# A change to a kernel

A Trainium2 kernel in raw Bass. Each change is traced through the code before it is run; then its result is given, and at the end why.

## The inputs

From the reference program:

~~~python
kernel_name = 'mk_adaln_attn_ffn_d1_seqx_r8_04c0f9'
~~~

The reference program's inputs, by name, type and shape:

~~~text
x: float32 [8, 128, 128]
itok_B_0_63: int32 [8]
condB_zX: float32 [8]
condB_zY: float32 [8]
condB_zR: float32 [8]
L0_cond_W: float32 [64, 128, 128]
L0_cond_b: float32 [64, 128]
L0_attn_Wq: float32 [128, 128]
L0_attn_bq: float32 [128]
L0_attn_Wk: float32 [128, 128]
L0_attn_bk: float32 [128]
L0_attn_Wv: float32 [128, 128]
L0_attn_bv: float32 [128]
L0_attn_Wo: float32 [128, 128]
L0_attn_bo: float32 [128]
L0_attn_Wq_lsr: float32 [16, 8, 32]
L0_attn_Wk_lsr: float32 [16, 8, 32]
L0_ffn_Wg: float32 [128, 8]
L0_ffn_W1: float32 [8, 128, 256]
L0_ffn_W2: float32 [8, 128, 256]
L0_ffn_W3: float32 [8, 256, 128]
~~~

## The kernel

This version passes the check below. Parts that the changes do not touch are left out, as marked.

~~~python
import concourse.bass as bass
from concourse import mybir
from contextlib import ExitStack
def adaln_attention_reaction_moe(
    nc: bass.Bass,
    x: bass.AP,
    category: bass.AP,
    coef_x: bass.AP,
    coef_y: bass.AP,
    coef_r: bass.AP,
    cond_w: bass.AP,
    cond_b: bass.AP,
# ... lines 13 to 27 left out
):
# ... lines 29 to 36 left out
    B, T, D = x.shape
    CATS = cond_w.shape[0]
    H, DH, RANK = wq_lsr.shape
    E, _, HID = w1.shape
    PAIRS = B // 2
    HALF = B // 2
    QR = 4
# ... lines 44 to 49 stand in the diff
    ctx = ExitStack()
    with ctx:
        def sb(name, shape, dt=F32):
            return ctx.enter_context(nc.sbuf_tensor(name, shape, dt))
        def pb(name):
# ... lines 55 to 60 stand in the diff
        proj_w = sb("proj_w", [128, 3, D])
        wk_nat = sb("wk_nat", [128, D])
        lsr_nat = sb("lsr_nat", [128, 2, RANK])
        cols_in = sb("cols_in", [128, 3])
        bo_rows = sb("bo_rows", [T, D])
        cat_row = sb("cat_row", [1, B], I32)
        cat_i = sb("cat_i", [CATS, B], I32)
        coef_rows = sb("coef_rows", [T, 3, B])
        w_gate_sb = sb("w_gate_sb", [D, E])
# ... lines 70 to 72 left out
        ident_b = sb("ident_b", [128, 128], BF16)
        causal_b = sb("causal_b", [T, QC, T], BF16)
        head_rows = sb("head_rows", [128, H])
# ... lines 76 to 82 left out
        fold = sb("fold", [128, 128])
        wkT = sb("wkT", [D, 128])
        bk_fold = sb("bk_fold", [128, 1])
        cat_f = sb("cat_f", [CATS, B])
        onehot = sb("onehot", [CATS, B])
        cond_bias = sb("cond_bias", [D, B])
# ... lines 89 to 101 stand in the diff
        probs = sb("probs", [T, 2, QC, T])
        row_sum = sb("row_sum", [T, 2, QC, QR])
        inv_sum = sb("inv_sum", [T, 2 * H])
        probsT = sb("probsT", [T, 2, QC, T])
# ... lines 106 to 124 left out
        pick = sb("pick", [T, 2, 2, E])
        gates = sb("gates", [T, 2, E])
        tanh_u = sb("tanh_u", [128, 2, 2 * T])
        silu_u = sb("silu_u", [128, 2, 2 * T])
# ... lines 129 to 134 stand in the diff
        ps_y = [pb("ps_y0"), pb("ps_y1")]
        ps_m = pb("ps_m")
        in_x = [sem("in_x0"), sem("in_x1")]
        in_cat = sem("in_cat")
# ... lines 139 to 144 stand in the diff
        in_rows = sem("in_rows")
        in_coef = sem("in_coef")
        in_gate = sem("in_gate")
# ... lines 148 to 151 left out
        c_heads = sem("c_heads")
# ... lines 153 to 161 left out
        wk_mm = sem("wk_mm")
# ... lines 163 to 173 left out
        hT_mm = sem("hT_mm")
        hT_cp = sem("hT_cp")
        q_mm = sem("q_mm")
        q_cp = sem("q_cp")
        k_mm = sem("k_mm")
# ... lines 179 to 187 stand in the diff
        pT_done = sem("pT_done")
        pT_cp = sem("pT_cp")
        av_done = sem("av_done")
        yraw_cp = sem("yraw_cp")
        inv_done = sem("inv_done")
# ... lines 193 to 207 left out
        duT_cp = sem("duT_cp")
# ... lines 209 to 211 left out
        top_done = sem("top_done")
# ... lines 213 to 224 left out
        acc_done = sem("acc_done")
        out_done = sem("out_done")
# ... lines 227 to 250 stand in the diff
            pool.memset(stencil[:, :], 0.0).then_inc(c_stencil, 1)
            pool.iota(part_i[:, :], pattern=[[0, 1]], base=0, channel_multiplier=1).then_inc(c_iota, 1)
            pool.iota(expert_i[:, :], pattern=[[1, E]], base=0, channel_multiplier=0).then_inc(c_iota, 1)
            pool.wait_ge(c_id, 1)
            pool.affine_select(out=ident[:, :], in_=ident[:, :], compare_op=ALU.not_equal, fill=1.0,
                               base=0, pattern=[[-1, 128]], channel_multiplier=1).then_inc(c_id, 1)
            pool.wait_ge(c_heads, 1)
            pool.affine_select(out=head_rows[:, :], in_=head_rows[:, :], compare_op=ALU.is_ge, fill=0.0,
                               base=0, pattern=[[-DH, H]], channel_multiplier=1).then_inc(c_heads, 1)
# ... lines 260 to 265 stand in the diff
            for n, (first, size, base, value) in enumerate(
                    [(0, T, 0, -2.0), (0, T, 1, 1.0), (0, T, -1, 1.0), (0, 1, -1, 2.0), (T - 1, 1, 2 - T, 2.0)]):
                pool.wait_ge(c_stencil, n + 1)
# ... lines 269 to 325 stand in the diff
                                                accum_out=row_sum[:, g // QR, c, g % QR:g % QR + 1])
                last.then_inc(exp_done, 1)
# ... lines 328 to 334 stand in the diff
            def copy_yT(p):
                act.wait_ge(yT_mm, p + 1)
                nc.scalar.activation(yT[:, :, :], ps_m[:, 0:2 * T].rearrange("h (b i) -> h b i", b=2), ACT.Identity,
                                     bias=cols_in[:, 2:3]).then_inc(yT_cp, 1)
            def reaction(p):
                act.wait_ge(x1_done, p + 1)
                act.wait_ge(coef_staged, p + 1)
                for b in range(2):
                    last = nc.scalar.activation(react[:, b, :], x1[:, b, 1:D + 1], ACT.Identity,
                                                scale=coef_p[:, 2, b:b + 1], bias=coef_p[:, 3, b:b + 1])
                last.then_inc(react_done, 1)
            def copy_duT(p):
                act.wait_ge(duT_mm, p + 1)
                nc.scalar.activation(duT[:, :, :], ps_m[:, 0:2 * T].rearrange("d (b s) -> d b s", b=2), ACT.Copy)\
                    .then_inc(duT_cp, 1)
            def tanh_slot(f, s):
                act.wait_ge(uv_done, SLOTS * f + s + 1)
                nc.scalar.activation(tanh_u[:, s % 2, :], ps_uv[s % 2][:, 0:2 * T], ACT.Tanh, scale=0.5)\
                    .then_inc(tanh_done, 1)
            def tanh_gap(f):
                act.wait_ge(gap_done, f + 1)
# ... lines 356 to 373 stand in the diff
                    act.wait_ge(in_w12[1], 16)
                nc.scalar.activation(w12_hi[:, :, 2 * q:2 * q + 2, :], w12_nat[:, :, 2 * q:2 * q + 2, :], ACT.Copy)\
                    .then_inc(hi_done, 1)
            act.wait_ge(lsr_tr, 1)
            nc.scalar.activation(lsrT[:, :, :], ps_s[1][0:RANK, 0:256].rearrange("r (i h) -> r i h", i=2), ACT.Copy)\
                .then_inc(lsr_cp, 1)
# ... lines 380 to 413 stand in the diff
                    tanh_gap(PAIRS - 1)
        @block.vector
        def _(dve):
            def row_max(p, g):
# ... lines 418 to 434 stand in the diff
            def invert_sums(p):
                dve.wait_ge(exp_done, GROUPS * (p + 1))
                nc.vector.reciprocal(inv_sum[:, :], row_sum[:, :, :, :].rearrange("i b c r -> i (b c r)"))\
                    .then_inc(inv_done, 1)
            def norm_y(p):
                dve.wait_ge(ytr_done, p + 1)
                dve.wait_ge(inv_done, p + 1)
                nc.vector.tensor_tensor(
                    y_nat[:, :, :].rearrange("i b (h d) -> i (b h) d", h=H),
                    ps_m[:, 0:2 * D].rearrange("i (n d) -> i n d", d=DH),
                    inv_sum[:, :].rearrange("i (n a) -> i n a", a=1).to_broadcast([T, 2 * H, DH]),
                    ALU.mult).then_inc(ynorm_done, 1)
            def first_residual(p):
                dve.wait_ge(o_done, p + 1)
# ... lines 449 to 455 stand in the diff
                dve.wait_ge(x1_done, p + 1)
                nc.vector.tensor_copy(x1[:, :, 0:D + 2:D + 1], x1[:, :, 2:D:D - 3]).then_inc(x1_edges, 1)
            def diffuse(p):
# ... lines 459 to 463 left out
                for b in range(2):
                    nc.vector.scalar_tensor_tensor(du_part[:, b, :], side_sum[:, b, :], coef_p[:, 0, b:b + 1],
                                                   react_x[:, b, :], ALU.mult, ALU.add).then_inc(dup_done, 1)
                dve.wait_ge(lap_done, p + 1)
                for b in range(2):
                    dve.wait_ge(dup_done, 2 * p + b + 1)
                    last = nc.vector.scalar_tensor_tensor(du[:, b, :], ps_m[:, D * b:D * b + D],
                                                          coef_p[:, 1, b:b + 1], du_part[:, b, :],
# ... lines 472 to 478 stand in the diff
                nc.vector.tensor_copy(duT_hi[:, :], flat).then_inc(duh_cp, 1)
                dve.wait_ge(duh_cp, p + 1)
                nc.vector.tensor_tensor(duT_lo[:, :], flat, duT_hi[:, :].bitcast(F32), ALU.subtract)\
                    .then_inc(dul_cp, 1)
            def rank_experts(f):
# ... lines 484 to 487 left out
                last.then_inc(top_done, 1)
                dve.wait_ge(top_done, f + 1)
                nc.vector.tensor_tensor(gap[:, :].rearrange("t (b a) -> t b a", a=1), top8[:, :, 0:1],
                                        top8[:, :, 1:2], ALU.subtract).then_inc(gap_done, 1)
# ... lines 492 to 496 left out
            def weigh_experts(f):
                dve.wait_ge(gap_tanh, f + 1)
                for k, sign in enumerate((0.25, -0.25)):
                    nc.vector.tensor_scalar(gate2[:, :, k:k + 1], gap_t[:, :].rearrange("t (b a) -> t b a", a=1),
                                            sign, 0.25, ALU.mult, ALU.add).then_inc(gate2_done, 1)
                dve.wait_ge(index_f, f + 1)
                dve.wait_ge(gate2_done, 2 * f + 2)
                for b in range(2):
                    for k in range(2):
                        nc.vector.tensor_scalar(pick[:, k, b, :], expert_f[:, :], top_f[:, b, k:k + 1],
                                                gate2[:, b, k:k + 1], ALU.is_equal, ALU.mult).then_inc(picked, 1)
# ... lines 508 to 510 left out
            def silu(f, s):
                dve.wait_ge(tanh_done, SLOTS * f + s + 1)
                nc.vector.scalar_tensor_tensor(silu_u[:, s % 2, :], tanh_u[:, s % 2, :], 1.0,
                                               ps_uv[s % 2][:, 0:2 * T], ALU.add, ALU.mult).then_inc(silu_done, 1)
            def gate_hidden(f, s):
                dve.wait_ge(silu_done, SLOTS * f + s + 1)
                nc.vector.tensor_tensor(hidden[:, s % 2, :, :].rearrange("h b t -> h (b t)"), silu_u[:, s % 2, :],
                                        ps_uv[s % 2][:, 2 * T:4 * T], ALU.mult).then_inc(hid_done, 1)
            def add_expert(f, e):
                dve.wait_ge(y_done, SLOTS * f + 2 * e + 2)
# ... lines 521 to 532 left out
            def bias_h(half):
                dve.wait_ge(hT_mm, half + 1)
                part = slice(HALF * half, HALF * half + HALF)
                nc.vector.tensor_tensor(hT[:, part, :], ps_uv[1][:, :].rearrange("d (b t) -> d b t", b=HALF),
                                        cond_bias[:, part].rearrange("d (b a) -> d b a", a=1)
                                        .to_broadcast([D, HALF, T]), ALU.add).then_inc(hT_cp, 1)
            def bias_k(half):
                dve.wait_ge(k_mm, half + 1)
                nc.vector.tensor_scalar(qk_all[:, 2 * half:2 * half + 2, 1, :],
                                        ps_y[1][:, :].rearrange("h (p t) -> h p t", p=2), bk_fold[:, 0:1], None,
                                        ALU.add).then_inc(k_cp, 1)
            def w1_rest(q):
                dve.wait_ge(hi_done, q + 1)
                nc.vector.tensor_tensor(w12_lo[:, 0, 2 * q:2 * q + 2, :], w12_nat[:, 0, 2 * q:2 * q + 2, :],
                                        w12_hi[:, 0, 2 * q:2 * q + 2, :].bitcast(F32), ALU.subtract)\
                    .then_inc(lo_done, 1)
            nc.vector.memset(v_pad[:, :, :], 0.0).then_inc(c_zero, 1)
            nc.vector.memset(result[:, :, :], 0.0).then_inc(out_done, 1)
            dve.wait_ge(c_id, 2)
            nc.vector.tensor_copy(ident_b[:, :], ident[:, :]).then_inc(c_id, 1)
            dve.wait_ge(in_cond_b, 32)
            dve.wait_ge(c_iota, 2)
            nc.vector.tensor_copy(cat_f[:, :], cat_i[:, :]).then_inc(cast_done, 1)
# ... lines 556 to 564 left out
            dve.wait_ge(c_heads, 3)
# ... lines 566 to 570 left out
            nc.vector.tensor_copy(cond_bias[:, :], ps_y[0][:, 0:B]).then_inc(cb_cp, 1)
            dve.wait_ge(cb_cp, 1)
            bias_h(0)
            dve.wait_ge(wk_mm, 1)
            nc.vector.tensor_copy(wkT[:, :], ps_y[1][:, 0:128]).then_inc(wk_cp, 1)
# ... lines 576 to 586 stand in the diff
            nc.vector.tensor_copy(coef[:, :, 0, :], rows(0)).then_inc(coef_done, 1)
            nc.vector.tensor_copy(coef[:, :, 1, :], rows(1)).then_inc(coef_done, 1)
# ... lines 589 to 619 stand in the diff
                    if s == 1:
                        weigh_experts(f)
# ... lines 622 to 641 stand in the diff
                if s == 0:
                    rank_experts(PAIRS - 1)
                if s == 1:
                    weigh_experts(PAIRS - 1)
# ... lines 646 to 649 left out
        def _(pe):
            mm = nc.tensor.matmul
            def transpose_x(half):
                pe.wait_ge(in_x[half], 16)
                if half:
                    pe.wait_ge(v_cp, half)
                for b in range(HALF):
                    last = nc.tensor.transpose(ps_uv[0][:, T * b:T * b + T], x_nat[:, HALF * half + b, :], ident[:, :])
                last.then_inc(xT_mm, 1)
            def condition(half):
                pe.wait_ge(xT_cp, half + 1)
                if half:
                    pe.wait_ge(hT_cp, half)
# ... lines 663 to 669 stand in the diff
                if half:
                    pe.wait_ge(q_cp, half)
                mm(ps_y[0][:, :], proj_wT[:, 0, :], hT[:, HALF * half:HALF * half + HALF, :],
                   start=True, stop=True).then_inc(q_mm, 1)
            def project_k(half):
                if half:
                    pe.wait_ge(k_cp, half)
                mm(ps_y[1][:, :], wkT[:, :], hT[:, HALF * half:HALF * half + HALF, :],
                   start=True, stop=True).then_inc(k_mm, 1)
            def project_v(half):
                pe.wait_ge(xT_cp, half + 1)
                for b in range(HALF):
                    last = mm(ps_uv[0][:, D * b:D * b + D], hT[:, HALF * half + b, :], proj_wT[:, 1, :],
                              start=True, stop=True)
                last.then_inc(v_mm, 1)
# ... lines 685 to 700 stand in the diff
                last.then_inc(pT_done, 1)
            def weigh_values(p, g):
                b, r = g // QR, g % QR
# ... lines 704 to 713 stand in the diff
                last.then_inc(av_done, 1)
            def transpose_y(p):
                pe.wait_ge(yraw_cp, 2 * p + 2)
# ... lines 717 to 719 left out
            def transpose_y_back(p):
                pe.wait_ge(ynorm_done, p + 1)
                for b in range(2):
                    last = nc.tensor.transpose(ps_m[:, T * b:T * b + T], y_nat[:, b, :], ident[:, :])
                last.then_inc(yT_mm, 1)
            def project_out(p):
                pe.wait_ge(yT_cp, p + 1)
                for b in range(2):
                    last = mm(ps_m[:, D * b:D * b + D], yT[:, b, :], proj_wT[:, 2, :], start=True, stop=True)
                last.then_inc(o_done, 1)
            def laplace_tokens(p):
                pe.wait_ge(x1_done, p + 1)
                mm(ps_m[:, 0:2 * D], stencil[:, :], x1[:, :, 1:D + 1], start=True, stop=True).then_inc(lap_done, 1)
            def transpose_du(p):
                pe.wait_ge(du_done, p + 1)
# ... lines 735 to 742 stand in the diff
            def expert_up(f, s):
# ... lines 744 to 746 left out
                if s >= 2:
                    pe.wait_ge(hid_done, SLOTS * f + s - 1)
# ... lines 749 to 756 left out
            def expert_down(f, s):
                e, c = s // 2, s % 2
                pe.wait_ge(hid_done, SLOTS * f + s + 1)
                if c == 0 and e >= 2:
                    pe.wait_ge(acc_done, E * f + e - 1)
                for b in range(2):
                    last = mm(ps_y[e % 2][:, D * b:D * b + D], hidden[:, s % 2, b, :], w3_sb[:, e, c, :],
# ... lines 764 to 770 stand in the diff
            pe.wait_ge(in_lsr, 32)
            for i in range(2):
                last = nc.tensor.transpose(ps_s[1][0:RANK, 128 * i:128 * i + 128], lsr_nat[:, i, :], ident[:, :])
# ... lines 774 to 776 left out
            mm(ps_t[:, 0:128], lsrT[:, 1, :], lsrT[:, 0, :], start=True, stop=True).then_inc(fold_mm, 1)
            pe.wait_ge(onehot_done, 1)
            mm(ps_y[0][:, 0:B], cond_b_sb[:, :], onehot[:, :], start=True, stop=True).then_inc(cb_mm, 1)
            condition(0)
            pe.wait_ge(fold_cp, 1)
# ... lines 782 to 788 stand in the diff
            pe.wait_ge(wk_cp, 2)
            project_k(0)
# ... lines 791 to 797 stand in the diff
                if 1 <= g <= GROUPS:
# ... lines 799 to 840 stand in the diff
                    expert_down(PAIRS - 1, s - 1)
            expert_down(PAIRS - 1, SLOTS - 1)
# ... lines 843 to 862 left out
~~~

## The check

Each version is built for the chip and then run in the instruction-level simulator with its race detector on. The run must end, and the outputs must be finite and agree with the reference within bounds. A version can fail by a data race, a semaphore race, a deadlock, NaN or inf, wrong values, a read of memory that it has not written, or a refusal by the build. The simulator fills memory that was never written with NaN and refuses most reads of bytes that still belong to an earlier tile.

## Change 1, to the kernel above

~~~diff
--- before.py
+++ after.py
@@ -44,6 +44,8 @@
     QC = H // QR
     SLOTS = 2 * E
     GROUPS = 2 * QR
+    PARTS = 3
+    STACK = PARTS * PARTS * DH
     SCALE = float(RANK) ** -0.5
     MASKED = -1e30
     assert D == T == H * DH == 128 and HID == 256 and B == 8 and QC == 4
@@ -55,6 +57,10 @@
             return ctx.enter_context(nc.psum_tensor(name, [128, 512], F32))
         def sem(name):
             return ctx.enter_context(nc.semaphore(name))
+        def stack_of(p, i, rows):
+            return stack[rows, i, :, :] if p == 1 else stack_kept[rows, i, max(0, p - 1), :, :]
+        def later(p):
+            return not isinstance(p, int) or p > 0
         x_nat = sb("x_nat", [T, B, D])
         cond_w_sb = sb("cond_w_sb", [D, B, D])
         cond_b_sb = sb("cond_b_sb", [CATS, D])
@@ -89,13 +95,15 @@
         w12_hi = sb("w12_hi", [D, 2, E, HID], F32R)
         w12_lo = sb("w12_lo", [D, 2, E, HID], F32R)
         coef = sb("coef", [T, PAIRS, 4, 2])
-        xT = sb("xT", [D, B, T])
+        xT = sb("xT", [D, HALF, T])
         hT = sb("hT", [D, B, T])
         qk_all = sb("qk_all", [128, PAIRS, 2, 2 * T])
+        qk_parts = sb("qk_parts", [128, PAIRS, PARTS, 2, 2 * T], BF16)
+        qk_rest = sb("qk_rest", [128, 2, 2 * T])
+        stack_kept = sb("stack_kept", [STACK, 2, PAIRS - 1, H, 2 * T], BF16)
         v_all = sb("v_all", [T, PAIRS, 2, D])
         xbo_all = sb("xbo_all", [T, PAIRS, 2, D])
-        qk = sb("qk", [128, 2, 2, T])
-        k_head = sb("k_head", [128, 2, QR, QC, T])
+        stack = sb("stack", [STACK, 2, H, 2 * T], BF16)
         v_pad = sb("v_pad", [T, 2 * QC, 160])
         coef_p = sb("coef_p", [T, 4, 2])
         neg_max = sb("neg_max", [T, 2, QC])
@@ -129,6 +137,8 @@
         hidden = sb("hidden", [128, 2, 2, T])
         acc = sb("acc", [T, 2, D])
         result = sb("result", [T, 2, D])
+        q_trip = nc.dram_tensor("q_trip", [PAIRS, PARTS, DH, H, 2 * T], BF16).ap()
+        k_trip = nc.dram_tensor("k_trip", [PAIRS, 2 * PARTS - 1, DH, H, 2 * T], BF16).ap()
         ps_uv = [pb("ps_uv0"), pb("ps_uv1")]
         ps_s = [pb("ps_s0"), pb("ps_s1")]
         ps_t = pb("ps_t")
@@ -139,6 +149,7 @@
         in_cond_w = [sem(f"in_cond_w{b}") for b in range(B)]
         in_cond_b = sem("in_cond_b")
         in_proj = sem("in_proj")
+        in_wo = sem("in_wo")
         in_wk = sem("in_wk")
         in_lsr = sem("in_lsr")
         in_cols = sem("in_cols")
@@ -179,9 +190,14 @@
         k_cp = sem("k_cp")
         v_mm = sem("v_mm")
         v_cp = sem("v_cp")
-        qk_staged = sem("qk_staged")
+        part_cp = [sem(f"part_cp{a}") for a in range(PARTS)]
+        rest_done = sem("rest_done")
+        q_out = [sem(f"q_out{p}") for p in range(PAIRS)]
+        k_out = [sem(f"k_out{p}") for p in range(PAIRS)]
+        q_in = [sem(f"q_in{p}") for p in range(PAIRS)]
+        k_in = [sem(f"k_in{p}") for p in range(PAIRS)]
+        stack_in = sem("stack_in")
         v_staged = sem("v_staged")
-        k_masked = sem("k_masked")
         s_done = sem("s_done")
         max_done = sem("max_done")
         exp_done = sem("exp_done")
@@ -227,24 +243,59 @@
         block = ctx.enter_context(nc.Block())
         @block.sync
         def _(sp):
+            def gather_weights(half):
+                for b in range(HALF * half, HALF * half + HALF):
+                    cat = sp.value_load(cat_row[0:1, b:b + 1], min_val=0, max_val=CATS - 1)
+                    sp.dma_start(cond_w_sb[:, b, :], cond_w[bass.ds(cat, 1), :, :].rearrange("a d h -> (a d) h"))\
+                      .then_inc(in_cond_w[b], 16)
+            def k_through_dram(p):
+                for a in range(PARTS):
+                    sp.wait_ge(part_cp[a], p + 1)
+                    for row in ([a, a + PARTS] if a < PARTS - 1 else [a]):
+                        sp.dma_start(k_trip[p, row].rearrange("d h t -> h d t"), qk_parts[:, p, a, 1, :])\
+                          .then_inc(k_out[p], 16)
+                sp.wait_ge(k_out[p], 16 * (2 * PARTS - 1))
+                for g in range(PARTS):
+                    rows = slice(PARTS * DH * g, PARTS * DH * (g + 1))
+                    sp.dma_start(stack_of(p, 1, rows),
+                                 k_trip[p, g:g + PARTS].rearrange("a d h t -> (a d) h t")).then_inc(k_in[p], 16)
+            def stage_stack(f):
+                for i in range(2):
+                    sp.dma_start(stack[:, i, :, :], stack_kept[:, i, bass.ds(f + 1, 1), :, :]
+                                 .rearrange("k p h t -> k (p h) t")).then_inc(stack_in, 16)
+            def store(f):
+                sp.wait_ge(acc_done, E * f + E)
+                sp.dma_start(out[bass.ds(2 * f, 2)].rearrange("b t d -> t b d"), result[:, :, :])\
+                  .then_inc(out_done, 16)
             sp.dma_start(cat_row[:, :], category.rearrange("(a b) -> a b", a=1)).then_inc(in_cat, 16)
             sp.dma_start(x_nat[:, 0:HALF, :], x[0:HALF].rearrange("b t d -> t b d")).then_inc(in_x[0], 16)
             sp.wait_ge(in_cat, 16)
-            for b in range(B):
-                cat = sp.value_load(cat_row[0:1, b:b + 1], min_val=0, max_val=CATS - 1)
-                sp.dma_start(cond_w_sb[:, b, :], cond_w[bass.ds(cat, 1), :, :].rearrange("a d h -> (a d) h"))\
-                  .then_inc(in_cond_w[b], 16)
+            gather_weights(0)
             sp.dma_start(x_nat[:, HALF:B, :], x[HALF:B].rearrange("b t d -> t b d")).then_inc(in_x[1], 16)
+            gather_weights(1)
+            k_through_dram(0)
             for i, w in enumerate((w1, w2)):
                 sp.dma_start(w12_nat[:, i, :, :], w.rearrange("e d h -> d e h")).then_inc(in_w12[i], 16)
             sp.dma_start(w3_sb[:, :, :, :], w3.rearrange("e (c h) d -> h e c d", c=2)).then_inc(in_w3, 16)
-            with sp.Fori(0, PAIRS) as f:
-                sp.wait_ge(acc_done, E * f + E)
-                sp.dma_start(out[bass.ds(2 * f, 2)].rearrange("b t d -> t b d"), result[:, :, :])\
-                  .then_inc(out_done, 16)
+            for p in range(1, PAIRS):
+                k_through_dram(p)
+            for p in range(2, PAIRS):
+                sp.wait_ge(k_in[p], 16 * PARTS)
+                sp.wait_ge(q_in[p], 16 * PARTS)
+            with sp.Fori(0, PAIRS - 2) as f:
+                sp.wait_ge(s_done, GROUPS * (f + 2))
+                stage_stack(f)
+                store(f)
+            store(PAIRS - 2)
+            store(PAIRS - 1)
             sp.wait_ge(out_done, 16 * PAIRS + 1)
         @block.gpsimd
         def _(pool):
+            pool.dma_start(cat_i[:, :], category.rearrange("(a b) -> a b", a=1).to_broadcast([CATS, B]))\
+                .then_inc(in_cond_b, 16)
+            pool.dma_start(cond_b_sb[:, :], cond_b).then_inc(in_cond_b, 16)
+            for i, v in enumerate((bk, bq, bv)):
+                pool.dma_start(cols_in[:, i:i + 1], v.rearrange("(p a) -> p a", a=1)).then_inc(in_cols, 16)
             pool.memset(ident[:, :], 0.0).then_inc(c_id, 1)
             pool.memset(causal_b[:, :, :], 0.0).then_inc(c_causal, 1)
             pool.memset(head_rows[:, :], 1.0).then_inc(c_heads, 1)
@@ -260,6 +311,12 @@
             pool.wait_ge(c_heads, 2)
             pool.affine_select(out=head_rows[:, :], in_=head_rows[:, :], compare_op=ALU.is_ge, fill=0.0,
                                base=DH - 1, pattern=[[DH, H]], channel_multiplier=-1).then_inc(c_heads, 1)
+            pool.dma_start(proj_w[:, 2, :], wo).then_inc(in_wo, 16)
+            pool.dma_start(bo_rows[:, :], bo.rearrange("(a d) -> a d", a=1).to_broadcast([T, D])).then_inc(in_rows, 16)
+            for i, v in enumerate((coef_x, coef_y, coef_r)):
+                pool.dma_start(coef_rows[:, i, :], v.rearrange("(a b) -> a b", a=1).to_broadcast([T, B]))\
+                    .then_inc(in_coef, 16)
+            pool.dma_start(w_gate_sb[:, :], w_gate).then_inc(in_gate, 16)
             pool.wait_ge(c_causal, 1)
             pool.affine_select(out=causal_b[:, :, :], in_=causal_b[:, :, :], compare_op=ALU.is_ge, fill=MASKED,
                                base=0, pattern=[[0, QC], [-1, T]], channel_multiplier=1).then_inc(c_causal, 1)
@@ -269,57 +326,50 @@
                 cells = stencil[:, first:first + size]
                 pool.affine_select(out=cells, in_=cells, compare_op=ALU.not_equal, fill=value,
                                    base=base, pattern=[[-1, size]], channel_multiplier=1).then_inc(c_stencil, 1)
-            def mask_keys(rows):
-                for r in rows:
-                    for c in range(QC):
-                        last = pool.tensor_scalar(k_head[:, :, r, c, :], qk[:, 1, :, :],
-                                                  head_rows[:, QR * c + r:QR * c + r + 1], 1.0, ALU.mult, ALU.mult)
-                    last.then_inc(k_masked, 1)
+            def q_through_dram(p):
+                for a in range(PARTS):
+                    pool.wait_ge(part_cp[a], p + 1)
+                    pool.dma_start(q_trip[p, a].rearrange("d h t -> h d t"), qk_parts[:, p, a, 0, :])\
+                        .then_inc(q_out[p], 16)
+                pool.wait_ge(q_out[p], 16 * PARTS)
+                for g in range(PARTS):
+                    rows = slice(PARTS * DH * g, PARTS * DH * (g + 1))
+                    pool.dma_start(stack_of(p, 0, rows),
+                                   q_trip[p].rearrange("a d h t -> (a d) h t")).then_inc(q_in[p], 16)
             def sides(p):
                 pool.wait_ge(x1_edges, p + 1)
                 pool.tensor_tensor(side_sum[:, :, :], x1[:, :, 0:D], x1[:, :, 2:D + 2], ALU.add)\
                     .then_inc(side_done, 1)
-            pool.wait_ge(c_heads, 3)
-            pool.wait_ge(qk_staged, 1)
-            mask_keys(range(QR))
+            q_through_dram(0)
             pool.wait_ge(in_rows, 16)
             for half in range(2):
                 pool.wait_ge(in_x[half], 16)
                 for b in range(HALF * half, HALF * half + HALF):
                     last = pool.tensor_tensor(xbo_all[:, b // 2, b % 2, :], x_nat[:, b, :], bo_rows[:, :], ALU.add)
                 last.then_inc(xbo_done, 1)
+            for p in range(1, PAIRS):
+                q_through_dram(p)
             for q in range(QC):
                 pool.wait_ge(hi_done, q + 1)
                 pool.tensor_tensor(w12_lo[:, 1, 2 * q:2 * q + 2, :], w12_nat[:, 1, 2 * q:2 * q + 2, :],
                                    w12_hi[:, 1, 2 * q:2 * q + 2, :].bitcast(F32), ALU.subtract).then_inc(lo_done, 1)
             sides(0)
-            pool.wait_ge(qk_staged, 2)
-            mask_keys(range(QR))
             with pool.Fori(0, PAIRS - 1) as f:
                 sides(f + 1)
-                mask_keys(range(QR))
         @block.scalar
         def _(act):
-            for i, w in enumerate((wq, wv, wo)):
-                act.dma_start(proj_w[:, i, :], w).then_inc(in_proj, 16)
             for i, w in enumerate((wq_lsr, wk_lsr)):
                 act.dma_start(lsr_nat[:, i, :], w.rearrange("h d r -> (h d) r")).then_inc(in_lsr, 16)
             act.dma_start(wk_nat[:, :], wk).then_inc(in_wk, 16)
-            act.dma_start(cat_i[:, :], category.rearrange("(a b) -> a b", a=1).to_broadcast([CATS, B]))\
-               .then_inc(in_cond_b, 16)
-            act.dma_start(cond_b_sb[:, :], cond_b).then_inc(in_cond_b, 16)
-            for i, v in enumerate((bq, bk, bv)):
-                act.dma_start(cols_in[:, i:i + 1], v.rearrange("(p a) -> p a", a=1)).then_inc(in_cols, 16)
-            act.dma_start(bo_rows[:, :], bo.rearrange("(a d) -> a d", a=1).to_broadcast([T, D])).then_inc(in_rows, 16)
-            for i, v in enumerate((coef_x, coef_y, coef_r)):
-                act.dma_start(coef_rows[:, i, :], v.rearrange("(a b) -> a b", a=1).to_broadcast([T, B]))\
-                   .then_inc(in_coef, 16)
-            act.dma_start(w_gate_sb[:, :], w_gate).then_inc(in_gate, 16)
+            for i, w in enumerate((wq, wv)):
+                act.dma_start(proj_w[:, i, :], w).then_inc(in_proj, 16)
             def exps(p, g):
                 G = GROUPS * p + g
                 act.wait_ge(max_done, G + 1)
-                if g >= 2 or not isinstance(p, int):
+                if g >= 2 or later(p):
                     act.wait_ge(pT_done, G - 1)
+                if g == 0 and later(p):
+                    act.wait_ge(inv_done, p)
                 for c in range(QC):
                     last = nc.scalar.activation(probs[:, g % 2, c, :], ps_s[g % 2][:, T * c:T * c + T], ACT.Exp,
                                                 bias=neg_max[:, g % 2, c:c + 1],
@@ -328,7 +378,7 @@
             def copy_probsT(p, g):
                 G = GROUPS * p + g
                 act.wait_ge(pT_done, G + 1)
-                if g >= 2 or not isinstance(p, int):
+                if g >= 2 or later(p):
                     act.wait_ge(av_done, G - 1)
                 nc.scalar.activation(probsT[:, g % 2, :, :], ps_t[:, :].rearrange("j (c i) -> j c i", c=QC), ACT.Copy)\
                     .then_inc(pT_cp, 1)
@@ -356,18 +406,24 @@
                 nc.scalar.activation(gap_t[:, :], gap[:, :], ACT.Tanh, scale=0.5).then_inc(gap_tanh, 1)
             def copy_xT(half):
                 act.wait_ge(xT_mm, half + 1)
-                nc.scalar.activation(xT[:, HALF * half:HALF * half + HALF, :],
+                if half:
+                    act.wait_ge(hT_mm, half)
+                nc.scalar.activation(xT[:, :, :],
                                      ps_uv[0][:, :].rearrange("d (b t) -> d b t", b=HALF), ACT.Copy).then_inc(xT_cp, 1)
             def copy_q(half):
                 act.wait_ge(q_mm, half + 1)
                 nc.scalar.activation(qk_all[:, 2 * half:2 * half + 2, 0, :],
                                      ps_y[0][:, :].rearrange("h (p t) -> h p t", p=2), ACT.Identity,
-                                     bias=cols_in[:, 0:1]).then_inc(q_cp, 1)
+                                     bias=cols_in[:, 1:2]).then_inc(q_cp, 1)
             def copy_v(half):
                 act.wait_ge(v_mm, half + 1)
                 nc.scalar.activation(v_all[:, 2 * half:2 * half + 2, :, :],
                                      ps_uv[0][:, :].rearrange("t (p b h) -> t p b h", p=2, b=2), ACT.Copy)\
                     .then_inc(v_cp, 1)
+            def first_part(p):
+                act.wait_ge(q_cp, p // 2 + 1)
+                act.wait_ge(k_cp, p // 2 + 1)
+                nc.scalar.activation(qk_parts[:, p, 0, :, :], qk_all[:, p, :, :], ACT.Copy).then_inc(part_cp[0], 1)
             def round_w12(q):
                 if q == 0:
                     act.wait_ge(in_w12[0], 16)
@@ -380,34 +436,51 @@
             copy_xT(0)
             act.wait_ge(in_cols, 48)
             copy_q(0)
+            first_part(0)
             copy_v(0)
-            fill = {0: [lambda: copy_xT(1)], 2: [lambda: copy_q(1)], 3: [lambda: copy_v(1), lambda: round_w12(0)],
-                    4: [lambda: round_w12(1)], 5: [lambda: round_w12(2)], 6: [lambda: round_w12(3)]}
-            for g in range(GROUPS + 1):
-                if g < GROUPS:
-                    exps(0, g)
-                if g >= 1:
-                    copy_probsT(0, g - 1)
-                for step in fill.get(g, []):
-                    step()
+            copy_xT(1)
+            first_part(1)
+            copy_q(1)
+            copy_v(1)
+            first_part(2)
+            first_part(3)
+            for g in range(GROUPS):
+                exps(0, g)
+                if g >= GROUPS - QC:
+                    round_w12(g - GROUPS + QC)
+            exps(1, 0)
             copy_yT(0)
+            exps(1, 1)
+            copy_probsT(1, 0)
             reaction(0)
             copy_duT(0)
-            with act.Fori(0, PAIRS - 1) as f:
+            copy_probsT(1, 1)
+            exps(1, 2)
+            copy_probsT(1, 2)
+            exps(1, 3)
+            copy_probsT(1, 3)
+            def body(f, ahead):
                 for s in range(SLOTS):
+                    if 2 <= s <= QR + 1:
+                        copy_probsT(f + 1, QR + s - 2)
+                    if ahead and s >= SLOTS - QR:
+                        copy_probsT(f + 2, s - SLOTS + QR)
                     tanh_slot(f, s)
-                    if s < GROUPS:
-                        exps(f + 1, s)
-                    if 1 <= s <= GROUPS:
-                        copy_probsT(f + 1, s - 1)
+                    if s < QR:
+                        exps(f + 1, QR + s)
+                    if ahead and 10 <= s < 10 + QR:
+                        exps(f + 2, s - 10)
                     if s == 0:
                         tanh_gap(f)
+                    if s == 7:
+                        copy_yT(f + 1)
+                    if s == 8:
+                        reaction(f + 1)
                     if s == 11:
-                        copy_yT(f + 1)
-                    if s == 12:
-                        reaction(f + 1)
-                    if s == 14:
                         copy_duT(f + 1)
+            with act.Fori(0, PAIRS - 2) as f:
+                body(f, True)
+            body(PAIRS - 2, False)
             for s in range(SLOTS):
                 tanh_slot(PAIRS - 1, s)
                 if s == 0:
@@ -418,17 +491,31 @@
                 dve.wait_ge(s_done, GROUPS * p + g + 1)
                 nc.vector.tensor_reduce(neg_max[:, g % 2, :], ps_s[g % 2][:, :].rearrange("i (c j) -> i c j", c=QC),
                                         AX, ALU.max, negate=True).then_inc(max_done, 1)
-            def stage_pair(p, gone):
-                if gone is not None:
-                    dve.wait_ge(s_done, GROUPS * gone)
-                nc.vector.tensor_copy(qk[:, :, :, :], qk_all[:, bass.ds(p, 1), :, :]
-                                      .rearrange("h p i (b t) -> h (p i) b t", b=2)).then_inc(qk_staged, 1)
-                if gone is not None:
-                    dve.wait_ge(av_done, GROUPS * gone)
+            def copy_probsT(p, g):
+                G = GROUPS * p + g
+                dve.wait_ge(pT_done, G + 1)
+                if g >= 2 or later(p):
+                    dve.wait_ge(av_done, G - 1)
+                nc.vector.tensor_copy(probsT[:, g % 2, :, :], ps_t[:, :].rearrange("j (c i) -> j c i", c=QC))\
+                    .then_inc(pT_cp, 1)
+            def stage_values(p):
+                if later(p):
+                    dve.wait_ge(av_done, GROUPS * p)
                 nc.vector.tensor_copy(
                     v_pad[:, :, :].rearrange("j n (r x) -> j n r x", r=QR)[:, :, :, 0:DH],
                     v_all[:, bass.ds(p, 1), :, :].rearrange("j p b (c r d) -> j (p b c) r d", c=QC, r=QR))\
                     .then_inc(v_staged, 1)
+            def other_parts(p):
+                dve.wait_ge(part_cp[0], p + 1)
+                if p:
+                    dve.wait_ge(part_cp[2], p)
+                nc.vector.tensor_tensor(qk_rest[:, :, :], qk_all[:, p, :, :], qk_parts[:, p, 0, :, :], ALU.subtract)\
+                    .then_inc(rest_done, 1)
+                dve.wait_ge(rest_done, p + 1)
+                nc.vector.tensor_copy(qk_parts[:, p, 1, :, :], qk_rest[:, :, :]).then_inc(part_cp[1], 1)
+                dve.wait_ge(part_cp[1], p + 1)
+                nc.vector.tensor_tensor(qk_parts[:, p, 2, :, :], qk_rest[:, :, :], qk_parts[:, p, 1, :, :],
+                                        ALU.subtract).then_inc(part_cp[2], 1)
             def copy_yraw(p, b):
                 dve.wait_ge(av_done, GROUPS * p + QR * (b + 1))
                 nc.vector.tensor_copy(yT_raw[:, b, :], ps_m[:, T * b:T * b + T]).then_inc(yraw_cp, 1)
@@ -449,7 +536,7 @@
                 nc.vector.tensor_tensor(x1[:, :, 1:D + 1], ps_m[:, 0:2 * D].rearrange("t (b d) -> t b d", b=2),
                                         xbo_all[:, bass.ds(p, 1), :, :].rearrange("t p b d -> t (p b) d"),
                                         ALU.add).then_inc(x1_done, 1)
-                if not isinstance(p, int):
+                if later(p):
                     dve.wait_ge(react_done, p)
                 nc.vector.tensor_copy(coef_p[:, :, :], coef[:, bass.ds(p, 1), :, :]
                                       .rearrange("t p k b -> t (p k) b")).then_inc(coef_staged, 1)
@@ -472,7 +559,7 @@
                                                           ALU.mult, ALU.add)
                 last.then_inc(du_done, 1)
             def split_duT(p):
-                if not isinstance(p, int):
+                if later(p):
                     dve.wait_ge(uv_done, SLOTS * p)
                 dve.wait_ge(duT_cp, p + 1)
                 flat = duT[:, :, :].rearrange("d b t -> d (b t)")
@@ -576,11 +663,13 @@
             nc.vector.tensor_copy(bk_fold[:, :], ps_y[1][:, 128:129]).then_inc(wk_cp, 1)
             dve.wait_ge(wk_cp, 2)
             bias_k(0)
-            dve.wait_ge(k_cp, 1)
-            dve.wait_ge(q_cp, 1)
+            other_parts(0)
+            bias_h(1)
             dve.wait_ge(v_cp, 1)
             dve.wait_ge(c_zero, 1)
-            stage_pair(0, None)
+            stage_values(0)
+            other_parts(1)
+            bias_k(1)
             dve.wait_ge(in_coef, 48)
             def rows(i):
                 return coef_rows[:, i, :].rearrange("t (p b) -> t p b", b=2)
@@ -589,31 +678,37 @@
             nc.vector.tensor_scalar(coef[:, :, 2, :], rows(2), -1.0, None, ALU.mult).then_inc(coef_done, 1)
             nc.vector.scalar_tensor_tensor(coef[:, :, 3, :], rows(0), -2.0, rows(2), ALU.mult, ALU.add)\
                 .then_inc(coef_done, 1)
-            fill = {1: [lambda: bias_h(1)], 3: [lambda: bias_k(1), lambda: copy_yraw(0, 0)],
-                    4: [lambda: w1_rest(0)], 5: [lambda: w1_rest(1), lambda: copy_yraw(0, 0)],
-                    6: [lambda: w1_rest(2)], 7: [lambda: w1_rest(3)]}
-            fill[3] = fill[3][:1]
+            fill = {1: [lambda: other_parts(2)], 2: [lambda: other_parts(3)], 4: [lambda: w1_rest(0)],
+                    5: [lambda: w1_rest(1), lambda: copy_yraw(0, 0)], 6: [lambda: w1_rest(2)], 7: [lambda: w1_rest(3)]}
             for g in range(GROUPS):
                 row_max(0, g)
+                if g >= 1:
+                    copy_probsT(0, g - 1)
                 for step in fill.get(g, []):
                     step()
+            copy_probsT(0, GROUPS - 1)
+            invert_sums(0)
+            row_max(1, 0)
             copy_yraw(0, 1)
-            invert_sums(0)
+            dve.wait_ge(v_cp, 2)
+            stage_values(1)
             norm_y(0)
-            dve.wait_ge(k_cp, 2)
-            dve.wait_ge(q_cp, 2)
-            dve.wait_ge(v_cp, 2)
-            stage_pair(1, 1)
+            row_max(1, 1)
             dve.wait_ge(xbo_done, 2)
             dve.wait_ge(coef_done, 4)
             first_residual(0)
             diffuse(0)
+            row_max(1, 2)
             split_duT(0)
-            with dve.Fori(0, PAIRS - 1) as f:
+            row_max(1, 3)
+            copy_yraw(1, 0)
+            def body(f, ahead):
                 for s in range(SLOTS):
                     silu(f, s)
-                    if s < GROUPS:
-                        row_max(f + 1, s)
+                    if s < QR:
+                        row_max(f + 1, QR + s)
+                    if ahead and 10 <= s < 10 + QR:
+                        row_max(f + 2, s - 10)
                     gate_hidden(f, s)
                     if s == 0:
                         rank_experts(f)
@@ -622,20 +717,24 @@
                     if s >= 2 and s % 2 == 0:
                         add_expert(f, s // 2 - 1)
                     if s == 5:
-                        copy_yraw(f + 1, 0)
-                    if s == 9:
                         copy_yraw(f + 1, 1)
                         invert_sums(f + 1)
-                    if s == 10:
+                    if s == 6:
                         norm_y(f + 1)
-                        stage_pair((f + 2) % PAIRS, f + 2)
-                    if s == 12:
+                        if ahead:
+                            stage_values(f + 2)
+                    if s == 8:
                         first_residual(f + 1)
-                    if s == 13:
+                    if s == 9:
                         diffuse(f + 1)
-                    if s == 15:
+                    if s == SLOTS - 1:
                         split_duT(f + 1)
+                        if ahead:
+                            copy_yraw(f + 2, 0)
                 add_expert(f, E - 1)
+            with dve.Fori(0, PAIRS - 2) as f:
+                body(f, True)
+            body(PAIRS - 2, False)
             for s in range(SLOTS):
                 silu(PAIRS - 1, s)
                 gate_hidden(PAIRS - 1, s)
@@ -663,7 +762,7 @@
                 for b in range(HALF):
                     pe.wait_ge(in_cond_w[HALF * half + b], 16)
                     last = mm(ps_uv[1][:, T * b:T * b + T], cond_w_sb[:, HALF * half + b, :],
-                              xT[:, HALF * half + b, :], start=True, stop=True)
+                              xT[:, b, :], start=True, stop=True)
                 last.then_inc(hT_mm, 1)
             def project_q(half):
                 pe.wait_ge(hT_cp, half + 1)
@@ -685,16 +784,26 @@
             def scores(p, g):
                 G = GROUPS * p + g
                 b, r = g // QR, g % QR
-                pe.wait_ge(k_masked, QR * p + r + 1)
-                if g >= 2 or not isinstance(p, int):
+                first_pair = isinstance(p, int) and p == 0
+                if g == 0:
+                    if isinstance(p, int) and p < 2:
+                        pe.wait_ge(q_in[p], 16 * PARTS)
+                        pe.wait_ge(k_in[p], 16 * PARTS)
+                    else:
+                        pe.wait_ge(stack_in, 32 * (p - 1))
+                if g >= 2 or later(p):
                     pe.wait_ge(exp_done, G - 1)
-                mm(ps_s[g % 2][:, :], ident_b[:, :], causal_b[:, :, :], start=True, stop=False)
-                mm(ps_s[g % 2][:, :], qk[:, 0, b, :], k_head[:, b, r, :, :], start=False, stop=True)\
-                    .then_inc(s_done, 1)
+                mm(ps_s[g % 2][:, :], ident_b[:, :], causal_b[:, :, :], start=True, stop=False, skip_group_check=True)
+                for c in range(QC):
+                    h = QR * c + r
+                    q, k = (stack_kept[:, i, 0, h, T * b:T * b + T] if first_pair else stack[:, i, h, T * b:T * b + T]
+                            for i in range(2))
+                    last = mm(ps_s[g % 2][:, T * c:T * c + T], q, k, start=False, stop=True, skip_group_check=True)
+                last.then_inc(s_done, 1)
             def transpose_probs(p, g):
                 G = GROUPS * p + g
                 pe.wait_ge(exp_done, G + 1)
-                if g >= 1 or not isinstance(p, int):
+                if g >= 1 or later(p):
                     pe.wait_ge(pT_cp, G)
                 for c in range(QC):
                     last = nc.tensor.transpose(ps_t[:, T * c:T * c + T], probs[:, g % 2, c, :], ident[:, :])
@@ -704,10 +813,12 @@
                 pe.wait_ge(pT_cp, GROUPS * p + g + 1)
                 if g == 0:
                     pe.wait_ge(v_staged, p + 1)
-                    if not isinstance(p, int):
-                        pe.wait_ge(top_done, p)
+                    if later(p):
+                        pe.wait_ge(duT_cp, p)
                 if g == QR:
                     pe.wait_ge(yraw_cp, 2 * p + 1)
+                    if later(p):
+                        pe.wait_ge(top_done, p)
                 for c in range(QC):
                     last = mm(ps_m[32 * c:32 * c + 32, T * b:T * b + T], v_pad[:, QC * b + c, 32 * r:32 * r + 32],
                               probsT[:, g % 2, c, :], start=r == 0, stop=r == QR - 1)
@@ -735,8 +846,10 @@
                 for b in range(2):
                     last = nc.tensor.transpose(ps_m[:, T * b:T * b + T], du[:, b, :], ident[:, :])
                 last.then_inc(duT_mm, 1)
-            def score_experts(p):
+            def score_experts(p, ahead=True):
                 pe.wait_ge(duT_cp, p + 1)
+                if ahead:
+                    pe.wait_ge(yraw_cp, 2 * p + 3)
                 for b in range(2):
                     last = mm(ps_m[:, E * b:E * b + E], duT[:, b, :], w_gate_sb[:, :], start=True, stop=True)
                 last.then_inc(lg_mm, 1)
@@ -764,7 +877,8 @@
                               start=c == 0 and b == 0, stop=c == 1, skip_group_check=True)
                 last.then_inc(y_done, 1)
             pe.wait_ge(c_id, 2)
-            pe.wait_ge(in_proj, 48)
+            pe.wait_ge(in_proj, 32)
+            pe.wait_ge(in_wo, 16)
             for i in range(3):
                 last = nc.tensor.transpose(ps_s[0][:, 128 * i:128 * i + 128], proj_w[:, i, :], ident[:, :])
             last.then_inc(proj_tr, 1)
@@ -782,7 +896,7 @@
             pe.wait_ge(in_wk, 16)
             pe.wait_ge(in_cols, 48)
             mm(ps_y[1][:, 0:128], wk_nat[:, :], fold[:, :], start=True, stop=True)
-            mm(ps_y[1][:, 128:129], fold[:, :], cols_in[:, 1:2], start=True, stop=True).then_inc(wk_mm, 1)
+            mm(ps_y[1][:, 128:129], fold[:, :], cols_in[:, 0:1], start=True, stop=True).then_inc(wk_mm, 1)
             pe.wait_ge(proj_cp, 1)
             pe.wait_ge(cb_cp, 1)
             project_q(0)
@@ -791,7 +905,11 @@
             project_v(0)
             pe.wait_ge(c_id, 3)
             pe.wait_ge(c_causal, 2)
-            fill = {0: transpose_x, 1: condition, 2: project_q, 3: lambda half: (project_k(half), project_v(half))}
+            transpose_x(1)
+            condition(1)
+            project_q(1)
+            project_k(1)
+            project_v(1)
             for g in range(GROUPS + 2):
                 if g < GROUPS:
                     scores(0, g)
@@ -799,42 +917,60 @@
                     transpose_probs(0, g - 1)
                 if g >= 2:
                     weigh_values(0, g - 2)
-                if g in fill:
-                    fill[g](1)
+            scores(1, 0)
             transpose_y(0)
+            transpose_probs(1, 0)
             transpose_y_back(0)
+            scores(1, 1)
             project_out(0)
+            transpose_probs(1, 1)
             pe.wait_ge(c_stencil, 6)
             laplace_tokens(0)
             transpose_du(0)
+            scores(1, 2)
+            weigh_values(1, 0)
+            weigh_values(1, 1)
+            scores(1, 3)
+            transpose_probs(1, 2)
+            weigh_values(1, 2)
+            transpose_probs(1, 3)
+            weigh_values(1, 3)
             pe.wait_ge(in_gate, 16)
             score_experts(0)
             pe.wait_ge(lo_done, 2 * QC)
             pe.wait_ge(in_w3, 16)
-            with pe.Fori(0, PAIRS - 1) as f:
+            def body(f, ahead):
                 for s in range(SLOTS):
                     expert_up(f, s)
-                    if s < GROUPS:
-                        scores(f + 1, s)
-                    if s == SLOTS - 1:
-                        score_experts(f + 1)
+                    if s < QR:
+                        scores(f + 1, QR + s)
+                    if ahead and 10 <= s < 10 + QR:
+                        scores(f + 2, s - 10)
                     if s >= 1:
                         expert_down(f, s - 1)
-                    if 1 <= s <= GROUPS:
-                        transpose_probs(f + 1, s - 1)
-                    if 2 <= s <= GROUPS + 1:
-                        weigh_values(f + 1, s - 2)
-                    if s == 10:
+                    if 1 <= s <= QR:
+                        transpose_probs(f + 1, QR + s - 1)
+                    if ahead and 11 <= s < 11 + QR:
+                        transpose_probs(f + 2, s - 11)
+                    if 2 <= s <= QR + 1:
+                        weigh_values(f + 1, QR + s - 2)
+                    if ahead and 12 <= s < 12 + QR:
+                        weigh_values(f + 2, s - 12)
+                    if s == 6:
                         transpose_y(f + 1)
+                    if s == 7:
+                        transpose_y_back(f + 1)
+                    if s == 8:
+                        project_out(f + 1)
+                    if s == 9:
+                        laplace_tokens(f + 1)
                     if s == 11:
-                        transpose_y_back(f + 1)
-                    if s == 12:
-                        project_out(f + 1)
-                    if s == 13:
-                        laplace_tokens(f + 1)
-                    if s == 14:
                         transpose_du(f + 1)
                 expert_down(f, SLOTS - 1)
+                score_experts(f + 1, ahead)
+            with pe.Fori(0, PAIRS - 2) as f:
+                body(f, True)
+            body(PAIRS - 2, False)
             for s in range(SLOTS):
                 expert_up(PAIRS - 1, s)
                 if s >= 1:
~~~

### Trace

1. The hunks in the diff's order.
 - Constants: `PARTS = 3`, `STACK = 9 * DH`; helpers `stack_of` and `later`.
 - SBUF: `xT` is halved; `qk` and `k_head` go; `qk_parts`, `qk_rest`, `stack_kept` and `stack` come. DRAM: `q_trip`, `k_trip`.
 - Semaphores: `in_wo`, `part_cp[3]`, `rest_done`, `q_out/k_out/q_in/k_in[p]`, `stack_in`; `qk_staged` and `k_masked` go.
 - SP: k trips through DRAM, `stage_stack`, stores partly unrolled.
 - Pool: takes over input DMAs, does q trips, loses `mask_keys`.
 - ACT: `cols_in` order, `first_part`, `exps`/`copy_probsT` moved.
 - DVE: pair 0's `copy_probsT`, `stage_values`, `other_parts`, new body.
 - PE: bf16 scores per head, second half of the projections hoisted, body one half pair ahead.

2. Shapes. QC = 4 and QR = 4 give H = 16 and DH = 8, so STACK = 72, within 128 partitions. `rows` are 0:24, 24:48 and 48:72. Part a of k goes to rows a and a+3 of five. Load g takes g..g+2: (0,1,2), (1,2,0), (2,0,1). The q stack repeats (0,1,2), so all nine products appear once. `stack_of` maps p = 0, 2, 3 to slots 0, 1, 2 and p = 1 to `stack`; `bass.ds(f + 1, 1)` fetches slots 1 and 2 for f = 0, 1. These agree.

3. Space in bytes per partition.
 - New: `qk_parts` 12288, `qk_rest` 2048, `stack_kept` 49152, `stack` 16384. Removed: 2048 (`qk`), 16384 (`k_head`), 2048 (`xT`). Net +59392.
 - Large tensors with E = 8: three w12 49152, w3 8192, x_nat/cond_w/hT/v_all/xbo 20480, qk_all 8192, xT 2048, the four new ones 79872, v_pad 5120, probs and probsT 8192. Sum 181248.
 - Token-sized ones, with unprinted shapes inferred from use: tanh/silu/hidden 6144, acc/result 2048, x1 1040, and about eleven of 1024, 11264. Sum 201744.
 - Constants and weights (proj_w, proj_wT, lsrT, ident, causal_b, fold and so on) come to about 9.5 KB, and small ones to under 1 KB. The total is near 212000, against about 208 KiB.
 It is tight, but no overflow follows from the printed lines; several declarations are left out.

4. Operands. The mask matmul has start=True over the bank. The head matmuls then take [72,128] bf16 operands from partition 0 with start=False on 128-column ranges. The Trainium skill's PSUM page says a matmul without the first flag accumulates where the bit is set, and the mask sets all of them. The trip stores pair a `[16, 8, 256]` DRAM view with a `[128, 256]` source: equal count and order (partition = 8h + d). The destination view differs only in how dims are grouped, which no printed line forbids. Three bf16 parts keep fp32 precision closely.

5. Moved inputs. `cols_in` is now (bk, bq, bv). `copy_q` uses column 1, the `bk_fold` matmul column 0, `copy_yT` column 2. `in_proj` reaches 32 and `in_wo` 16, and both are awaited. `in_cond_b` still gets 32.

6. Start-up. Does the hoisted second half close a cycle? DVE: `bias_k(0)`, `other_parts(0)` (part_cp[0] ≥ 1), `bias_h(1)` (hT_mm ≥ 2). ACT: `copy_q(0)`, `first_part(0)`, `copy_v(0)`, `copy_xT(1)` with hT_mm ≥ 1, which protects the halved `xT`. PE: `transpose_x(1)` needs v_cp ≥ 1, `condition(1)` xT_cp ≥ 2, `project_q(1)` hT_cp ≥ 2, `project_k(1)` k_cp ≥ 1. Each value has an earlier producer. `other_parts(p)` reuses `qk_rest` only after part_cp[2] ≥ p.

7. DRAM trips. SP waits 16·5 on `k_out[p]` and Pool 16·3 on `q_out[p]` before reading back. Each pair has its own semaphore, so the full-count rule of the Trainium skill's DMA page holds. PE waits 48 on each input for pairs 0 and 1.

8. `stack` reuse. At f = 0 SP waits s_done ≥ 16, so pairs 0 and 1 have been scored; PE's `scores(2,0)` at s = 10 waits stack_in ≥ 32. s_done 16 comes at s = 3 of the same body. At f = 1: s_done ≥ 24, then 64. SP passes `store(0)` first, which needs acc_done 8 from the preceding body. No cycle, and the two increments of one stage are awaited whole. Slots 1 and 2 are awaited by SP's k_in/q_in loop.

9. `pT_cp` is now incremented by DVE and ACT. Can they mix? ACT's first, for G = 8, waits pT_done ≥ 9. `transpose_probs(1,0)` waits pT_cp ≥ 8 beforehand, so all DVE increments have landed.

10. Pair 0 loop. At g = 5 DVE's `copy_yraw(0,0)` needs av_done 4, from PE's turn 5; PE's turn 6 needs yraw_cp 1. At turn g DVE's copy of g-1 needs av_done g-2, from PE's turn g-1. `w1_rest(q)` needs hi_done q+1, from ACT after `exps(0,4+q)`.

11. Bridge. PE `scores(1,0)` needs exp_done 7; DVE then does `row_max(1,0)` and `copy_yraw(0,1)`, giving yraw_cp 2 for `transpose_y`. `exps(1,0)` waits inv_done ≥ 1, covering `row_sum`. `exps(1,1)` needs max_done 10 after `norm_y(0)`; `transpose_probs(1,1)` needs pT_cp 9. `weigh_values(1,0)` waits duT_cp ≥ 1, so ACT has finished reading `ps_m`. `score_experts(0)` waits yraw_cp ≥ 3, DVE's `copy_yraw(1,0)` after av_done 12.

12. Body, f = 0. PE s = 2, `weigh_values(1,4)`: pT_cp 13, yraw_cp 3, top_done 1, from `rank_experts(0)` at s = 0. av_done 16 arrives at s = 5 and `copy_yraw(1,1)` gives 4 for `transpose_y` at s = 6. Then norm at 6, back at 7, out and residual at 8, Laplace and diffuse at 9, du at 11. `weigh_values(2,0)` at s = 12 waits duT_cp ≥ 2 and v_staged ≥ 3, staged at s = 6 after av_done 16. `split_duT(1)` at s = 15 waits uv_done ≥ 16, already issued before PE's waits. `score_experts(1)` waits yraw_cp 5, DVE's fifth copy. f = 1 shifts all by one pair.

13. Last body, f = 2 as int: `later(3)` keeps the waits, `ahead` False drops pair 4 on every engine, and `score_experts(3, False)` drops the ninth yraw. SP stores four pairs; out_done ends at 65.

14. Every count traced meets a producer. The riskiest new access is `stage_stack` overwriting `stack`, closed by `sp.wait_ge(s_done, GROUPS * (f + 2))` and PE's `stack_in` wait. Remaining doubt: the tight SBUF total and the regrouped DMA shape. The forecast is a pass.

Verdict before the run: it passes the check (chance of passing: 80 in 100).

### Result

The version passed the check.

## Why change 1 passed

A near version failed with a data race:

~~~text
RaceCondition: Single-core race (core 0)
WRITE(row_sum) without proper synchronization with prior op READ(row_sum) which is DVE instruction #56, but this WRITE is only synchronized with DVE instructions through #55.
Prior Instruction I-938 : DVE Reciprocal wait:S[exp_done]>=8 out=[dt.float32@inv_sum_set:[[32, 128], [1, 32]]] in=[dt.float32@row_sum_set:[[32, 128], [1, 32]]]  update:S[inv_done]++1
Current Instruction I-480 : ACT Activation wait:S[pT_done]>=7 out=[dt.float32@probs_set:[[1024, 128], [1, 128]], dt.float32@row_sum_set:[[32, 128], [1, 1]]] in=[dt.float32@ps_s0_set:[[512, 128], [1, 128]], dt.float32@neg_max_set:[[8, 128], [1, 1]], 1, 0] func=ActivationFunctionType.Exp 
~~~

From that version to this one:

~~~diff
--- before.py
+++ after.py
@@ -369,4 +369,6 @@
                 if g >= 2 or later(p):
                     act.wait_ge(pT_done, G - 1)
+                if g == 0 and later(p):
+                    act.wait_ge(inv_done, p)
                 for c in range(QC):
                     last = nc.scalar.activation(probs[:, g % 2, c, :], ps_s[g % 2][:, T * c:T * c + T], ACT.Exp,
@@ -686,6 +688,6 @@
                     step()
             copy_probsT(0, GROUPS - 1)
+            invert_sums(0)
             row_max(1, 0)
-            invert_sums(0)
             copy_yraw(0, 1)
             dve.wait_ge(v_cp, 2)
~~~

The near version broke at `row_sum`, one buffer shared by all pairs. ACT's `exps(1, 0)` now runs in the bridge, close to DVE's `invert_sums(0)`, and writes the sums that the reciprocal reads for pair 0. `act.wait_ge(pT_done, G - 1)` is 7 there and orders PE's transposes, not DVE's read.

In the near version `row_max(1, 0)` stood before `invert_sums(0)`. The wait `act.wait_ge(max_done, G + 1)` therefore covered DVE only through the instruction just before the reciprocal. The message says this: ordered through #55, the read is #56, with `exp_done` >= 8 on the Reciprocal and `pT_done` >= 7 on the Activation.

This version adds `act.wait_ge(inv_done, p)` at `g == 0`, so ACT waits for `inv_done` >= 1 before pair 1's first write. It also puts `invert_sums(0)` ahead of `row_max(1, 0)`. Which of the two edits alone would suffice is not run. In the body, `invert_sums(f + 1)` at s = 5 gives `inv_done` f + 2, exactly what `exps(f + 2, 0)` at s = 10 awaits.

The old kernel had `invert_sums` earlier on DVE than the next pair's `row_max`, whose `max_done` ACT awaited. The deciding rule comes from the message: a write must be ordered after the prior read on the other engine.

The trace in hindsight. The forecast was right. Step 11 decided it: "`exps(1,0)` waits inv_done ≥ 1, covering `row_sum`" is the line the near version lacked, though step 14 ranked `stage_stack` as riskier. No count is false, but step 2's "Part a of k goes to rows a and a+3 of five" holds only for parts 0 and 1: `else [a]` sends part 2 to row 2 alone, which is what the three loads listed there assume. Step 3's total "near 212000" rested partly on left-out declarations and inferred shapes; the pass settles that the allocation fits. Step 4's regrouped DMA view was also left open, and the pass settles that the build and simulator accept it. Neither doubt is settled on a chip by this run.

To carry over. When the next round's first write to a single-buffered accumulator is moved up beside the previous round's last reader, check that the writer is ordered after that reader: a wait on a semaphore incremented by that reader or by a later compute instruction of its engine does it, a wait on one incremented by an earlier instruction does not.
